# A change to a kernel

A Trainium2 kernel in raw Bass. Each change is traced through the code before it is run; then its result is given, and at the end why.

## The inputs

From the reference program:

~~~python
kernel_name = 'mk_adaln_d1_jaxref_r8_4a8789'
_drawn_inputs = setup_inputs
def setup_inputs(seed: int=0):
    np.random.seed(seed)
    _w = jnp.asarray
    def _L0_attn_setup():
        import jax, jax.numpy as jnp
        import numpy as np
        N_HEAD = 16
        key = jax.random.key(seed)
        k1, k2, k3 = jax.random.split(key, 3)
        B, T, C = (4, 256, 256)
        x = jax.random.normal(k1, (B, T, C), dtype=jnp.float32)
        w_attn = jax.random.normal(k2, (C, 3 * C), dtype=jnp.float32) * (1.0 / np.sqrt(C))
        b_attn = jnp.zeros((3 * C,), dtype=jnp.float32)
        w_proj = jax.random.normal(k3, (C, C), dtype=jnp.float32) * (1.0 / np.sqrt(C))
        b_proj = jnp.zeros((C,), dtype=jnp.float32)
        return {'x': x, 'w_attn': w_attn, 'b_attn': b_attn, 'w_proj': w_proj, 'b_proj': b_proj}
    _L0_attn_in = _L0_attn_setup()
    def _L0_ffn_setup():
        import jax, jax.numpy as jnp
        import numpy as np
        GROUP_SIZE = 64
        def ternary_quant(w_fp32, g=GROUP_SIZE):
            w = w_fp32.astype(jnp.bfloat16)
            w_g = w.reshape(-1, g)
            scale = jnp.clip(jnp.mean(jnp.abs(w_g), axis=-1, keepdims=True), 1e-08, None)
            q = jnp.clip(jnp.round(w_g / scale), -1, 1)
            w_hat = (q * scale).reshape(w.shape)
            return w + jax.lax.stop_gradient(w_hat - w)
        def rms_norm(x):
            eps = jnp.finfo(x.dtype).eps.astype(jnp.float32)
            xf = x.astype(jnp.float32)
            inv = jax.lax.rsqrt(jnp.mean(xf * xf, axis=-1, keepdims=True) + eps)
            return (xf * inv).astype(x.dtype)
        key = jax.random.key(seed)
        k1, k2, k3 = jax.random.split(key, 3)
        B, S, D = (2, 256, 256)
        H = 4 * D
        x = jax.random.normal(k1, (B, S, D), dtype=jnp.float32).astype(jnp.bfloat16)
        w_gate_up = jax.random.normal(k2, (2 * H, D), dtype=jnp.float32) * 0.02
        w_proj = jax.random.normal(k3, (D, H), dtype=jnp.float32) * 0.02
        return {'x': x, 'w_gate_up': w_gate_up, 'w_proj': w_proj}
    _L0_ffn_in = _L0_ffn_setup()
    _L0_c = _w((lambda *s: np.random.randn(*s).astype(np.float32) * 0.05)(4, 256))
    _L0_wmod = _w((lambda *s: np.random.randn(*s).astype(np.float32) * 0.05)(256, 6 * 256) * 256 ** (-0.5))
    _d = {'L0_attn_x': _L0_attn_in['x'], 'L0_attn_w_attn': _L0_attn_in['w_attn'], 'L0_attn_b_attn': _L0_attn_in['b_attn'], 'L0_attn_w_proj': _L0_attn_in['w_proj'], 'L0_attn_b_proj': _L0_attn_in['b_proj'], 'L0_ffn_w_gate_up': _L0_ffn_in['w_gate_up'], 'L0_ffn_w_proj': _L0_ffn_in['w_proj'], 'L0_c': _L0_c, 'L0_wmod': _L0_wmod}
    _x0 = _d['L0_attn_x']
    _d['L0_attn_x'] = jax.random.normal(jax.random.fold_in(jax.random.key(seed), 1), (4, 256, 256), dtype=_x0.dtype)
    del _x0
    return _d
def setup_inputs(seed=0):
    import zlib
    import numpy as np
    out = dict(_drawn_inputs(seed))
    spreads = {'L0_attn_b_attn': (0.0, 0.293), 'L0_attn_b_proj': (0.0, 0.303)}
    factors = {}
    for name, (base, spread) in spreads.items():
        noise = np.random.default_rng([zlib.crc32(name.encode()), seed]).standard_normal(out[name].shape)
        drawn = base * np.exp(spread * noise) if base else spread * noise
        out[name] = jnp.asarray(drawn.astype(out[name].dtype))
    for name, factor in factors.items():
        out[name] = (out[name] * factor).astype(out[name].dtype)
    return out
~~~

## The kernel

This version passes the check below. Parts that the changes do not touch are left out, as marked.

~~~python
from contextlib import ExitStack
import concourse.bass as bass
from concourse import mybir
F32 = mybir.dt.float32
F32R = mybir.dt.float32r
BF16 = mybir.dt.bfloat16
U16 = mybir.dt.uint16
ALU = mybir.AluOpType
ACT = mybir.ActivationFunctionType
AX = mybir.AxisListType
P = 128
BANK = 512
H = 16
LN_EPS = 1e-5
RMS_EPS = 2.0 ** -23
GROUP = 64
MASKED = -1e30
TERMS = [(0, 0), (0, 1), (0, 2), (1, 0), (1, 1), (2, 0)]
SHIFT_PARTS = 2
NU = H // 2
NRING = 3
NX = 2
QCH = 3
def plan(B, HT):
    ok = lambda b: 0 <= b < B
    steps = [("modT",), ("trA", 0), ("modc", 0), ("qk", 0), ("grow",), ("v", 0), ("trA", 1), ("qk", 1), ("modc", 1),
             ("v", 1)]
    steps += [("m", 0, u) for u in range(NU)] + [("maxT", 0), ("trA", 2), ("qk", 2)]
    for i in range(B):
        last = i == B - 1
        for u in range(NU):
            steps.append(("st", i, u))
            if ok(i + 1):
                steps.append(("m", i + 1, u))
            if u == 0 and i >= 1 and ok(i + 2):
                steps.append(("qk", i + 2))
            if u == 2 + 3 * last and ok(i - 1):
                steps.append(("tr2", i - 1))
            if u == 2 and ok(i - 2) and not last:
                steps += [("down", i - 2), ("ss", i - 2)]
            if i == 1 and u in (4, 5):
                steps += [('wT', 2 * u - 4), ('wT', 2 * u - 3)]
            if u == 5 - 2 * last:
                steps.append(("pv", i, 0))
            if u == 3 and last:
                steps += [("down", i - 2), ("ss", i - 2)]
            if i == 2 and u in (0, 1):
                steps.append(("wT", 10 + u))
            if i == 1 and u < 4:
                steps.append(("wT", u))
        gu = [("gu", i - 1, u) for u in range(HT // 2)] if i >= 1 else [None] * 4
        steps += [gu[0], ("pv", i, 1)]
        if ok(i + 2):
            steps.append(("v", i + 2))
        steps.append(gu[1])
        if ok(i + 1):
            steps.append(("maxT", i + 1))
        steps.append(("wo", i))
        if ok(i + 3):
            steps.append(("trA", i + 3))
        wd = [("wT", 8), ("wT", 9)] if i == 1 else [None] * 2
        steps += [wd[0], gu[2], wd[1], gu[3]]
    steps += [("tr2", B - 1), ("down", B - 2), ("gu", B - 1, 0), ("gu", B - 1, 1), ("ss", B - 2)]
    steps += [("gu", B - 1, u) for u in range(2, HT // 2)] + [("down", B - 1), ("last_ss", B - 1)]
    return [s for s in steps if s]
def number(steps, kinds):
    return {s: n for n, s in enumerate(s for s in steps if s[0] in kinds)}
def adaln_block(nc, x, w_attn, b_attn, w_proj, b_proj, w_gate_up, w_down, c, wmod, out):
    B, T, C = x.shape
    D = C // H
    CT = C // P
    QB = T // P
    HID = w_down.shape[1]
    HT = HID // P
    GT = 2 * HT
    GU = HT // 2
    UW = 2 * 3 * P
    SCALE = float(D) ** -0.5
    KS = len(TERMS) * D
    KX = KS + SHIFT_PARTS
    FIRST = {n: sum(range(n + 1, 4)) * D for n in (1, 2, 3)}
    NQ = GT * C + CT * HID
    QW = NQ // QCH
    QG = QW // GROUP
    STEPS_SCALE = GROUP.bit_length() + 1
    LOW_DVE = [(b, u) for b in range(B) for u in range(GU) if b == B - 1 or (b >= 1 and u >= GU // 2)]
    SQ_POOL = [(b, u) for b in range(B - 1) for u in range(GU // 2, GU)]
    SQ_ACT = [(b, u) for b in range(B) for u in range(GU) if (b, u) not in SQ_POOL]
    LOW_POOL = [(b, u) for b in range(B) for u in range(GU) if (b, u) not in LOW_DVE]
    STEPS = plan(B, HT)
    RING = number(STEPS, ("qk", "st", "m", "gu", "last_ss"))
    BANKS = number(STEPS, ("modT", "modc", "grow", "trA", "v", "pv", "wo", "down", "ss", "tr2", "maxT", "wT"))
    scratch = nc.dram_tensor("qk_parts", (2, 3, 2, C, T), BF16, kind="Internal").ap()
    gate_scratch = nc.dram_tensor("gates", (B, 2 * C), F32, kind="Internal").ap()
    ctx = ExitStack()
    with ctx:
        def sb(name, shape, dt=F32):
            return ctx.enter_context(nc.sbuf_tensor(name, shape, dt))
        def sem(name):
            return ctx.enter_context(nc.semaphore(name))
        xs = sb("xs", [P, B, QB, C])
        c_sb = sb("c_sb", [B, C])
        wat = sb("wat", [P, CT, 3 * C])
        wpr = sb("wpr", [P, CT, C])
        bqk_rows = sb("bqk_rows", [2, C])
        bqk_by_channel = sb("bqk_by_channel", [2, C])
        bqk = sb("bqk", [P, CT, 2])
# ... lines 108 to 124 left out
        modc = sb("modc", [P, 8, B])
# ... lines 126 to 131 left out
        hT = sb("hT", [P, CT, T])
        qk32 = sb("qk32", [P, 2 * CT, T])
        qkp = sb("qkp", [P, 3, 2 * CT, T], BF16)
# ... lines 135 to 150 left out
        with ExitStack() as start:
            def early(name, shape, dt=F32):
                return start.enter_context(nc.sbuf_tensor(name, shape, dt))
# ... lines 154 to 165 left out
        U = [ctx.enter_context(nc.psum_tensor(f"U{i}", [P, 2, BANK], F32)) for i in range(NRING)]
        X = [ctx.enter_context(nc.psum_tensor(f"X{i}", [P, BANK], F32)) for i in range(NX)]
# ... lines 168 to 189 left out
        qkhi_ready, wmin_ready, sum_ready = sem("qkhi_ready"), sem("wmin_ready"), sem("sum_ready")
        part_ready, shift_ready, shift_in = (
            sem(n) for n in ("part_ready", "shift_ready", "shift_in"))
        xn2_var, rstd2_ready, xr_ready, x1_ready, xn2_ready, h2lo_ready = (
            sem(n) for n in ("xn2_var", "rstd2_ready", "xr_ready", "x1_ready", "xn2_ready", "h2lo_ready"))
        silu_ready, hhi_ready, hlo_pool, rinv_ready, out_ready, out_sent = (
            sem(n) for n in ("silu_ready", "hhi_ready", "hlo_pool", "rinv_ready",
                             "out_ready", "out_sent"))
        def ring(*step):
            return U[RING[step] % NRING]
        def bank(*step):
            return X[BANKS[step] % NX]
        def frees(*step):
            if step in RING:
                return ring_free[RING[step] % NRING]
            return bank_free[BANKS[step] % NX]
        def filled(eng, *step):
            if step in RING:
                eng.wait_ge(ring_full, RING[step] + 1)
            else:
                eng.wait_ge(bank_full, BANKS[step] + 1)
        def read(eng, *step):
            if step in RING:
                eng.wait_ge(frees(*step), RING[step] // NRING + 1)
            else:
                eng.wait_ge(frees(*step), BANKS[step] // NX + 1)
        def squared(eng, b, u):
            if (b, u) in SQ_POOL:
                eng.wait_ge(sq_pool, SQ_POOL.index((b, u)) + 1)
            else:
                eng.wait_ge(sq_act, SQ_ACT.index((b, u)) + 1)
        def low_split(eng, b, u):
            if (b, u) in LOW_DVE:
                eng.wait_ge(hlo_dve, LOW_DVE.index((b, u)) + 1)
            else:
                eng.wait_ge(hlo_pool, LOW_POOL.index((b, u)) + 1)
        block = ctx.enter_context(nc.Block())
        @block.sync
        def _(sp):
            def load_x(b):
                sp.dma_start(xs[:, b, :, :], x[b].rearrange("(q p) c -> p q c", p=P)).then_inc(x_in[b], 16)
            def load_ternary(i):
                src = (w_gate_up[i * QW // C * P:(i + 1) * QW // C * P, :] if i < QCH - 1 else w_down)
                sp.dma_start(wraw[:, i * QW:(i + 1) * QW].rearrange("p (t n) -> p t n", n=C if i < QCH - 1 else HID),
                             src.rearrange("(t p) n -> p t n", p=P)).then_inc(wraw_in[i], 16)
            wa = w_attn.rearrange("(t p) n -> p t n", p=P)
            load_x(0)
            sp.dma_start(wqk_raw[:, :, :], wa[:, :, 0:2 * C]).then_inc(wqk_in, 16)
            load_x(1)
            sp.dma_start(wat[:, :, 2 * C:3 * C], wa[:, :, 2 * C:3 * C]).then_inc(wv_in, 16)
            sp.dma_start(bv[:, :], b_attn[2 * C:3 * C].unsqueeze(0).to_broadcast([P, C])).then_inc(bv_in, 16)
            load_x(2)
            load_ternary(0)
            load_x(3)
            load_ternary(1)
            sp.dma_start(wpr[:, :, :], w_proj.rearrange("(t p) n -> p t n", p=P)).then_inc(wpr_in, 16)
            sp.dma_start(bpr[:, :], b_proj.unsqueeze(0).to_broadcast([P, C])).then_inc(bpr_in, 16)
            def send_parts(b):
                if b >= 2:
                    sp.wait_ge(stack_in[b % 2], 16 * 6 * (b // 2))
                for i in range(3):
                    if i == 0:
                        sp.wait_ge(qkhi_ready, 2 * CT * (b + 1))
                    else:
                        sp.wait_ge(part_ready, 6 * b + 4 + i)
                    sp.dma_start(scratch[b % 2, i].rearrange("s (t p) n -> p (s t) n", p=P),
                                 qkp[:, i, :, :]).then_inc(parts_out[i], 16)
                    if b <= 1 and i >= 1:
                        read_part(b, i - 1)
                if b <= 1:
                    read_part(b, 2)
            def read_parts(b):
                filled(sp, "st", b - 2, NU - 1)
                for i in range(3):
                    read_part(b, i)
            def read_part(b, i):
                sp.wait_ge(parts_out[i], 16 * (b + 1))
                if b == 1 and i == 0:
                    filled(sp, "modc", 1)
                n = i + 1
                sp.dma_start(qst[b % 2][FIRST[n]:FIRST[n] + n * D, :, :],
                             scratch[b % 2, 0:n, 0].rearrange("i (d h) n -> i d (h n)", h=H)).then_inc(stack_in[b % 2], 16)
                n = 3 - i
                sp.dma_start(kst[b % 2][FIRST[n]:FIRST[n] + n * D, :, :],
                             scratch[b % 2, i:i + 1, 1].rearrange("i (d h) n -> i d (h n)", h=H)
                             .to_broadcast([n, D, H * T])).then_inc(stack_in[b % 2], 16)
            def send_shift(b):
                read(sp, "maxT", b)
                for i in range(SHIFT_PARTS):
                    sp.dma_start(qst[b % 2][KS + i:KS + i + 1, :, :], mparts[:, i, :]).then_inc(shift_in, 16)
            def send_out(b):
                for q in range(QB):
                    sp.wait_ge(out_ready, QB * b + q + 1)
                    sp.dma_start(out[b, q * P:(q + 1) * P, :], ob[:, q, :]).then_inc(out_sent, 16)
            send_parts(0)
            load_ternary(2)
            sp.wait_ge(grow_ready, 1)
            sp.dma_start(gate_scratch[:, :], grow[:, 2, :]).then_inc(gates_out, 16)
            sp.wait_ge(gates_out, 16)
            send_parts(1)
            send_shift(0)
# ... lines 291 to 301 left out
            for b in range(B - 2, B):
                send_out(b)
            sp.wait_ge(out_sent, 16 * QB * B)
        @block.gpsimd
        def _(pool):
# ... lines 307 to 322 left out
            def rsqrt(ready, count, out_, in_, done):
                pool.wait_ge(ready, count)
                nc.gpsimd.tensor_tensor(out_[:, :], in_[:, :], expo[:, :], ALU.pow).then_inc(done, 1)
            def residual(b):
                if b == 0:
                    pool.wait_ge(bpr_in, 16)
                    pool.wait_ge(gate_in, 16)
                if b >= 1:
                    pool.wait_ge(x1_ready, b)
                nc.gpsimd.tensor_tensor(gbp[:, :], gate[:, b, 0, :], bpr[:, :], ALU.mult).then_inc(pool_step, 1)
                pool.wait_ge(pool_step, b + 1)
                for q in range(QB):
                    nc.gpsimd.tensor_tensor(xr[:, q, :], xs[:, b, q, :], gbp[:, :], ALU.add).then_inc(xr_ready, 1)
            def scaled(i):
                mask = wmask[:, i * QW:(i + 1) * QW].rearrange("p (g n) -> p g n", n=GROUP)
                pool.wait_ge(wmask_ready, i + 1)
                nc.gpsimd.tensor_tensor(mask, mask, wscale[:, i * QG:(i + 1) * QG].unsqueeze(2).to_broadcast([P, QG, GROUP]),
                                        ALU.mult).then_inc(wmag_ready, 1)
            def hidden_low(b, u):
                n = GU * b + u
                pool.wait_ge(hhi_ready, n + 1)
                nc.gpsimd.tensor_tensor(hp[:, 1, 2 * u:2 * u + 2, :], hb[:, 2 * u:2 * u + 2, :],
                                        hp[:, 0, 2 * u:2 * u + 2, :].bitcast(F32), ALU.subtract).then_inc(hlo_pool, 1)
            def less_weights(i):
                cols = slice(i * QW, (i + 1) * QW)
                pool.wait_ge(what_ready, i + 1)
                nc.gpsimd.tensor_tensor(wmask[:, cols], wmask[:, cols], wb[:, cols], ALU.subtract)\
                    .then_inc(wmin_ready, 1)
            def plus_weights(i):
                cols = slice(i * QW, (i + 1) * QW)
                pool.wait_ge(wmin_ready, i + 1)
                nc.gpsimd.tensor_tensor(wmask[:, cols], wmask[:, cols], wb[:, cols], ALU.add).then_inc(wq_ready, 1)
            def square_sum(b, u):
                n = GU * b + u
# ... lines 357 to 363 left out
                if u >= 1:
                    nc.gpsimd.tensor_tensor(hsq[:, 0:2, :], hsq[:, 0:2, :], hsq[:, 2 * u:2 * u + 2, :],
                                            ALU.add).then_inc(sum_ready, 1)
                if u == GU - 1:
                    pool.wait_ge(sum_ready, GU * b + u)
                    nc.gpsimd.tensor_tensor(hsq[:, 0, :], hsq[:, 0, :], hsq[:, 1, :], ALU.add).then_inc(sum_ready, 1)
            def inverse_rms(b):
                read(pool, "ss" if b < B - 1 else "last_ss", b)
                nc.gpsimd.tensor_tensor(rinv[:, :], ms[:, :], expo[:, :], ALU.pow).then_inc(rinv_ready, 1)
            def gates():
                sgn, mag, res = grow[:, 0, :], grow[:, 1, :], grow[:, 2, :]
                read(pool, "grow")
                nc.gpsimd.tensor_scalar(sgn, res, 0.0, 2.0, ALU.is_ge, ALU.mult).then_inc(gate_step, 1)
                pool.wait_ge(gate_step, 1)
                nc.gpsimd.tensor_scalar(sgn, sgn, -1.0, None, ALU.add).then_inc(gate_step, 1)
                pool.wait_ge(gate_step, 2)
                nc.gpsimd.tensor_tensor(mag, sgn, res, ALU.mult).then_inc(gate_step, 1)
                pool.wait_ge(gate_step, 3)
                nc.gpsimd.tensor_scalar(mag, mag, 0.25, None, ALU.max).then_inc(gate_step, 1)
                pool.wait_ge(gate_step, 4)
                nc.gpsimd.tensor_tensor(res, sgn, mag, ALU.mult).then_inc(grow_ready, 1)
            def magnitudes(i):
# ... lines 386 to 389 left out
                n = GROUP // 2
                nc.gpsimd.tensor_tensor(sums[:, :, 0:n], mag[:, :, 0:n], mag[:, :, n:2 * n], ALU.add).then_inc(scale_step, 1)
                k = 1
                while n > 1:
                    n //= 2
                    pool.wait_ge(scale_step, STEPS_SCALE * i + k)
                    dst = sums[:, :, 0:n] if n > 1 else wabs[:, gs].unsqueeze(2)
                    nc.gpsimd.tensor_tensor(dst, sums[:, :, 0:n], sums[:, :, n:2 * n], ALU.add).then_inc(scale_step, 1)
                    k += 1
                pool.wait_ge(scale_step, STEPS_SCALE * i + k)
# ... lines 400 to 404 left out
            def rsqrt1(b):
                rsqrt(var_ready, b + 1, rstd, vareps, rstd_ready)
            def rsqrt2(b):
                rsqrt(xn2_var, b + 1, rstd, vareps, rstd2_ready)
# ... lines 409 to 460 left out
        def _(act):
            act.dma_start(c_sb[:, :], c).then_inc(c_in, 16)
            act.dma_start(bqk_rows[:, :], b_attn[0:2 * C].rearrange("(s n) -> s n", s=2)).then_inc(bqk_in, 16)
            act.dma_start(wmod_sb[:, :, 0:2 * C],
                          wmod.rearrange("(t p) n -> p t n", p=P)[:, :, 0:2 * C]).then_inc(wmod_in, 16)
            act.wait_ge(c_in, 16)
            nc.scalar.activation(c_sb[:, :], c_sb[:, :], ACT.Silu).then_inc(csil_ready, 1)
            def by_channel(dst, src, done):
                nc.scalar.activation(dst.rearrange("p (d h) -> p d h", h=H), src.rearrange("p (h d) -> p d h", d=D),
                                     ACT.Copy).then_inc(done, 1)
            act.wait_ge(bqk_in, 16)
            by_channel(bqk_by_channel[:, :], bqk_rows[:, :], bqk_ordered)
            act.dma_start(wmod_sb[:, :, 2 * C:6 * C],
                          wmod.rearrange("(t p) n -> p t n", p=P)[:, :, 2 * C:6 * C]).then_inc(gates_in, 16)
            act.wait_ge(wqk_in, 16)
            for k in range(CT):
                for s in range(2):
                    by_channel(wat[:, k, s * C:(s + 1) * C], wqk_raw[:, k, s * C:(s + 1) * C], wqk_ordered)
            def modulated(step, b, scale, shift, outs):
                filled(act, step, b)
                for t in range(CT):
                    for o in outs:
                        last = nc.scalar.activation(o[:, t, :], bank(step, b)[:, t * T:(t + 1) * T], ACT.Identity,
                                                    scale=modc[:, scale + t, b:b + 1], bias=modc[:, shift + t, b:b + 1])
                last.then_inc(frees(step, b), 1)
            def modulated1(b):
                if b == 0:
                    read(act, "modc", 0)
                else:
                    filled(act, "v", b - 1)
                modulated("trA", b, 2, 0, (hT,))
            def modulated2(b):
                read(act, "modc", 1)
                if b >= 1:
                    filled(act, "gu", b - 1, GU - 1)
                modulated("tr2", b, 6, 4, (h2, h2p[:, 0, :, :]))
            def qk(b):
                filled(act, "qk", b)
                if b == 0:
                    read(act, "modT")
                if b >= 1:
                    act.wait_ge(part_ready, 6 * b)
                    for i in range(3):
                        act.wait_ge(parts_out[i], 16 * b)
                for t in range(2 * CT):
                    nc.scalar.activation(qkp[:, 0, t, :], ring("qk", b)[:, t // CT, (t % CT) * T:(t % CT + 1) * T],
                                         ACT.Identity, bias=bqk[:, t % CT, t // CT:t // CT + 1]).then_inc(qkhi_ready, 1)
            def probabilities(b, u):
                filled(act, "st", b, u)
                if b >= 1:
                    filled(act, "pv", b - 1, u // (NU // CT))
                nc.scalar.activation(probs[:, u, :], ring("st", b, u)[:, :, :].rearrange("p a n -> p (a n)")[:, 0:UW],
                                     ACT.Exp, scale=SCALE).then_inc(frees("st", b, u), 1)
            def silu(b, u):
                filled(act, "gu", b, u)
                n = GU * b + u
                if n >= 2:
                    read(act, "gu", *divmod(n - 2, GU))
                nc.scalar.activation(sg[:, u % 2, :], ring("gu", b, u)[:, 0, :], ACT.Silu).then_inc(silu_ready, 1)
            def hidden_high(b, u):
                read(act, "gu", b, u)
                if b >= 1:
                    filled(act, "ss", b - 1)
                if b == 0:
                    act.wait_ge(wq_ready, QCH)
                hs = slice(2 * u, 2 * u + 2)
                nc.scalar.activation(hp[:, 0, hs, :], hb[:, hs, :], ACT.Copy).then_inc(hhi_ready, 1)
                if (b, u) in SQ_ACT:
                    nc.scalar.activation(hsq[:, hs, :], hb[:, hs, :], ACT.Square).then_inc(sq_act, 1)
            def cast_weights(i):
                cols = slice(i * QW, (i + 1) * QW)
                act.wait_ge(wraw_in[i], 16)
                nc.scalar.activation(wmask[:, cols], wraw[:, cols], ACT.Abs).then_inc(wabs_ready, 1)
                nc.scalar.activation(wb[:, cols], wraw[:, cols], ACT.Copy).then_inc(wb_ready, 1)
            def weight_signs(i):
                cols = slice(i * QW, (i + 1) * QW)
                act.wait_ge(wb_ready, i + 1)
                nc.scalar.activation(wsign[:, cols], wb[:, cols], ACT.Sign).then_inc(wsign_ready, 1)
            def weights(n):
                filled(act, "wT", n)
                src = bank("wT", n)[:, 0:BANK // 2].bitcast(BF16)
                if n < 8:
                    g, t = divmod(n, CT)
                    dst = wguT[:, t, g * BANK:(g + 1) * BANK]
                else:
                    dst = wdnT[:, 2 * (n - 8):2 * (n - 8) + 2, :]
                    src = src.rearrange("p (a n) -> p a n", n=C)
                nc.scalar.activation(dst, src, ACT.Copy).then_inc(frees("wT", n), 1)
            modulated1(0)
            qk(0)
            filled(act, "grow")
            nc.scalar.activation(grow[:, 2, :], bank("grow")[0:B, :], ACT.Copy).then_inc(frees("grow"), 1)
            modulated1(1)
            qk(1)
            for i in range(QCH):
                cast_weights(i)
            weight_signs(0)
            modulated1(2)
            for i in range(1, QCH):
                weight_signs(i)
            qk(2)
            for i in range(B):
                for u in range(NU):
                    probabilities(i, u)
                    if u == 0 and i >= 1 and i + 2 < B:
                        qk(i + 2)
                    late = 2 * (i == B - 1)
                    if u in (late, late + 1) and i >= 2:
                        hidden_high(i - 2, 2 + u - late)
                    if u == 2 + 3 * (i == B - 1) and i >= 1:
                        modulated2(i - 1)
                    if i == 1 and u < 4:
                        weights(u)
                    if i == 1 and u in (4, 5):
                        weights(2 * u - 4)
                        weights(2 * u - 3)
                    if i == 2 and u in (0, 1):
                        weights(10 + u)
                if i + 3 < B:
                    modulated1(i + 3)
                if i >= 1:
                    silu(i - 1, 0)
                    for u in range(1, GU):
                        silu(i - 1, u)
                        if u <= 2:
# ... lines 586 to 597 left out
        def _(dve):
            steps = [0]
            def link(*instructions):
                for ins in instructions:
                    ins.then_inc(dve_step, 1)
                steps[0] += len(instructions)
                dve.wait_ge(dve_step, steps[0])
            def moments(src, ready):
                link(*[nc.vector.bn_stats(bnst[:, q, :], src[:, q, :]) for q in range(QB)])
                link(*[nc.vector.bn_aggr(stat[:, q, :], bnst[:, q, :]) for q in range(QB)])
                nc.vector.tensor_scalar_add(vareps[:, :], stat[:, :, 1], LN_EPS).then_inc(ready, 1)
            def normalized(src, n, rsq, done):
                dve.wait_ge(rsq, n)
                for q in range(QB):
                    nc.vector.tensor_scalar(xn[:, q, :], src[:, q, :], stat[:, q, 0:1], rstd[:, q:q + 1],
                                            ALU.subtract, ALU.mult).then_inc(done, 1)
            def csil_columns():
                filled(dve, "modT")
                nc.vector.tensor_copy(bqk[:, :, :], bank("modT")[:, CT * B:CT * B + 2 * CT].rearrange("p (t s) -> p t s", s=2))
                nc.vector.tensor_copy(csT[:, :, :], bank("modT")[:, 0:CT * B].rearrange("p (t b) -> p t b", b=B))\
                    .then_inc(frees("modT"), 1)
            def modulation(n):
                filled(dve, "modc", n)
                part = bank("modc", n)[:, 0:4 * B].rearrange("p (j b) -> p j b", b=B)
                nc.vector.tensor_copy(modc[:, 4 * n:4 * n + 2, :], part[:, 0:2, :])
                nc.vector.tensor_scalar_add(modc[:, 4 * n + 2:4 * n + 4, :], part[:, 2:4, :], 1.0)\
                    .then_inc(frees("modc", n), 1)
            def threshold(i):
                mag = wmask[:, i * QW:(i + 1) * QW].rearrange("p (g n) -> p g n", n=GROUP)
                thr = wthr[:, i * QG:(i + 1) * QG]
                dve.wait_ge(wthr_ready, i + 1)
                nc.vector.tensor_tensor(mag, mag, thr.unsqueeze(2).to_broadcast([P, QG, GROUP]),
                                        ALU.is_gt).then_inc(wmask_ready, 1)
            def signed(i):
                w = wmask[:, i * QW:(i + 1) * QW]
                dve.wait_ge(wsign_ready, i + 1)
                dve.wait_ge(wmag_ready, i + 1)
                nc.vector.tensor_tensor(w, w, wsign[:, i * QW:(i + 1) * QW], ALU.mult).then_inc(what_ready, 1)
            def layernorm1(b):
                dve.wait_ge(x_in[b], 16)
                if b >= 1:
                    filled(dve, "trA", b - 1)
                if b >= 4:
                    filled(dve, "tr2", b - 4)
                moments(xs[:, b, :, :], var_ready)
                normalized(xs[:, b, :, :], b + 1, rstd_ready, xn_ready)
            def values(b):
# ... lines 645 to 649 left out
                else:
                    filled(dve, "pv", b - 2, CT - 1)
                for kb in range(QB):
                    dst = vz[b % 2][:, kb, :, :].rearrange("p (j a) n -> p j (a n)", a=2)
                    src = bank("v", b)[:, kb * C:(kb + 1) * C].rearrange("p (j a n) -> p j a n", a=2, n=D)
                    bias = bv[:, :].rearrange("p (j a n) -> p j a n", a=2, n=D)
                    for a in range(2):
                        last = nc.vector.tensor_tensor(dst[:, :, 48 * a:48 * a + D], src[:, :, a, :], bias[:, :, a, :],
                                                       ALU.add)
                last.then_inc(frees("v", b), 1)
            def part(b, n):
                if n == 0:
                    filled(dve, "qk", b)
                    for t in range(2 * CT):
                        dve.wait_ge(qkhi_ready, 2 * CT * b + CT * (t // CT + 1))
                        ins = nc.vector.scalar_tensor_tensor(
                            qk32[:, t, :], ring("qk", b)[:, t // CT, (t % CT) * T:(t % CT + 1) * T],
                            bqk[:, t % CT, t // CT:t // CT + 1], qkp[:, 0, t, :], ALU.add, ALU.subtract)
                        ins.then_inc(part_ready if t < 2 * CT - 1 else frees("qk", b), 1)
                elif n == 1:
                    read(dve, "qk", b)
                    dve.wait_ge(part_ready, 6 * b + 3)
                    nc.vector.tensor_copy(qkp[:, 1, :, :], qk32[:, :, :]).then_inc(part_ready, 2)
                else:
                    dve.wait_ge(part_ready, 6 * b + 5)
                    nc.vector.tensor_tensor(qkp[:, 2, :, :], qk32[:, :, :], qkp[:, 1, :, :], ALU.subtract)\
                        .then_inc(part_ready, 1)
            def maxima(b, u):
                filled(dve, "m", b, u)
                if b >= 1 and u == 0:
                    filled(dve, "maxT", b - 1)
                r = ring("m", b, u)
                nc.vector.tensor_reduce(nmax[:, 1, 2 * u:2 * u + 2], r[:, 0, :].rearrange("p (h n) -> p h n", n=T),
                                        axis=AX.X, op=ALU.max, negate=True)
                nc.vector.tensor_reduce(nmax[:, 0, 2 * u:2 * u + 2], r[:, 1, 0:2 * P].rearrange("p (h n) -> p h n", n=P),
                                        axis=AX.X, op=ALU.max, negate=True).then_inc(frees("m", b, u), 1)
            def shifts(b):
                filled(dve, "maxT", b)
                if b >= 1:
                    dve.wait_ge(shift_in, 16 * SHIFT_PARTS * b)
                m = bank("maxT", b)[0:H, 0:T]
                nc.vector.tensor_copy(mparts[:, 0, :], m).then_inc(shift_ready, 1)
                dve.wait_ge(shift_ready, b + 1)
                nc.vector.tensor_tensor(mparts[:, 1, :], m, mparts[:, 0, :], ALU.subtract).then_inc(frees("maxT", b), 1)
            def y(b, t):
                filled(dve, "pv", b, t)
                if b >= 1 and t == 0:
                    filled(dve, "wo", b - 1)
                link(nc.vector.reciprocal(rden[:, :], bank("pv", b, t)[:, T:2 * T]))
                nc.vector.tensor_tensor(yT[:, t, :], bank("pv", b, t)[:, 0:T], rden[:, :], ALU.mult)\
                    .then_inc(frees("pv", b, t), 1)
                read(dve, "pv", b, t)
            def add_attention(b):
                dve.wait_ge(gate_in, 16)
                filled(dve, "wo", b)
                last = [nc.vector.tensor_tensor(att[:, q, :], bank("wo", b)[:, q * C:(q + 1) * C], gate[:, b, 0, :],
                                                ALU.mult) for q in range(QB)][-1]
                last.then_inc(frees("wo", b), 1)
                read(dve, "wo", b)
                dve.wait_ge(xr_ready, QB * (b + 1))
                nc.vector.tensor_tensor(x1[b % 2][:, :, :], att[:, :, :], xr[:, :, :], ALU.add).then_inc(x1_ready, 1)
            def moments2(b):
                dve.wait_ge(x1_ready, b + 1)
                moments(x1[b % 2], xn2_var)
            def normalized2(b):
                filled(dve, "trA", min(b + 3, B - 1))
                normalized(x1[b % 2], b + 1, rstd2_ready, xn2_ready)
            def h2_low(b):
                read(dve, "tr2", b)
                nc.vector.tensor_tensor(h2p[:, 1, :, :], h2[:, :, :], h2p[:, 0, :, :].bitcast(F32), ALU.subtract)\
                    .then_inc(h2lo_ready, 1)
            def hidden_low(b, u):
                dve.wait_ge(hhi_ready, GU * b + u + 1)
                nc.vector.tensor_tensor(hp[:, 1, 2 * u:2 * u + 2, :], hb[:, 2 * u:2 * u + 2, :],
                                        hp[:, 0, 2 * u:2 * u + 2, :].bitcast(F32), ALU.subtract).then_inc(hlo_dve, 1)
            def hidden(b, u):
                if b == 0:
                    dve.wait_ge(wq_ready, 2)
                dve.wait_ge(silu_ready, GU * b + u + 1)
                if b >= 1:
                    squared(dve, b - 1, u)
                    low_split(dve, b - 1, u)
                nc.vector.tensor_tensor(hb[:, 2 * u:2 * u + 2, :].rearrange("p a n -> p (a n)"), sg[:, u % 2, :],
                                        ring("gu", b, u)[:, 1, :], ALU.mult).then_inc(frees("gu", b, u), 1)
            def mean_square(b):
                step = ("ss" if b < B - 1 else "last_ss", b)
                filled(dve, *step)
                sums = bank(*step) if b < B - 1 else ring(*step)[:, 0, :]
                nc.vector.tensor_scalar(ms[:, :], sums[:, 0:QB], 1.0 / HID, RMS_EPS, ALU.mult, ALU.add)\
                    .then_inc(frees(*step), 1)
            def output(b):
                filled(dve, "down", b)
                dve.wait_ge(rinv_ready, b + 1)
                link(*[nc.vector.scalar_tensor_tensor(att[:, q, :], bank("down", b)[:, q * C:(q + 1) * C],
                                                      rinv[:, q:q + 1], gate[:, b, 1, :], ALU.mult, ALU.mult)
                       for q in range(QB - 1)])
                nc.vector.scalar_tensor_tensor(att[:, QB - 1, :], bank("down", b)[:, (QB - 1) * C:QB * C],
                                               rinv[:, QB - 1:QB], gate[:, b, 1, :], ALU.mult, ALU.mult)\
                    .then_inc(frees("down", b), 1)
                if b >= 1:
                    dve.wait_ge(out_sent, 16 * QB * b)
                for q in range(QB):
                    if q == QB - 1:
                        read(dve, "down", b)
                    nc.vector.tensor_tensor(ob[:, q, :], att[:, q, :], x1[b % 2][:, q, :], ALU.add).then_inc(out_ready, 1)
            layernorm1(0)
            csil_columns()
# ... lines 757 to 759 left out
                part(0, n)
            values(0)
            layernorm1(2)
            modulation(1)
            for n in range(3):
                part(1, n)
            values(1)
            for u in range(NU):
                maxima(0, u)
            shifts(0)
            layernorm1(3)
            threshold(0)
            part(2, 0)
            for i in range(B):
                a, m, f, d = i + 2 < B, i + 1 < B, i >= 1, i >= 2
                for u in range(NU):
                    if u == 3 and d and m:
                        mean_square(i - 2)
                    if m:
                        maxima(i + 1, u)
                    if i == 0 and u == 3:
                        signed(0)
                    if i == 0 and u == 5:
                        threshold(1)
                    if a and u == 1 and i >= 1:
                        part(i + 2, 0)
                    if a and u in (2, 3):
                        part(i + 2, u - 1)
                    if i == 1 and u == 3:
                        threshold(2)
                    if u == 3 and not m:
                        y(i, 0)
                    if u == 3 and d:
                        if not m:
                            mean_square(i - 2)
                        output(i - 2)
                    if u == 4:
# ... lines 797 to 838 left out
        def _(pe):
            mm = nc.tensor.matmul
            def mod_transposed():
                pe.wait_ge(const_ready, 8)
                pe.wait_ge(csil_ready, 1)
                pe.wait_ge(bqk_ordered, 1)
                for t in range(CT):
                    nc.tensor.transpose(bank("modT")[:, t * B:(t + 1) * B], c_sb[:, t * P:(t + 1) * P], ident[0:B, 0:B])
                for t in range(CT):
                    last = nc.tensor.transpose(bank("modT")[:, CT * B + 2 * t:CT * B + 2 * t + 2], bqk_by_channel[:, t * P:(t + 1) * P],
                                               ident[0:2, 0:2])
                return last
# ... lines 851 to 863 left out
            def gate_rows():
                pe.wait_ge(gates_in, 16)
                for n, j in enumerate((2, 5)):
                    for k in range(CT):
                        last = mm(bank("grow")[0:B, n * C:(n + 1) * C], csT[:, k, :], wmod_sb[:, k, j * C:(j + 1) * C],
                                  start=(k == 0), stop=(k == CT - 1))
                return last
            def transposed(step, b):
                pe.wait_ge(xn_ready if step == "trA" else xn2_ready, QB * (b + 1))
                for t in range(CT):
                    for q in range(QB):
                        last = nc.tensor.transpose(bank(step, b)[:, t * T + q * P:t * T + (q + 1) * P],
                                                   xn[:, q, t * P:(t + 1) * P], ident[:, :])
                return last
            def q_and_k(b):
                read(pe, "trA", b)
                if b == 0:
                    pe.wait_ge(wqk_ordered, 2 * CT)
                for s in range(2):
                    for t in range(CT):
                        for k in range(CT):
                            last = mm(ring("qk", b)[:, s, t * T:(t + 1) * T], wat[:, k, s * C + t * P:s * C + (t + 1) * P], hT[:, k, :],
                                      start=(k == 0), stop=(k == CT - 1))
                return last
            def v(b):
                if b == 0:
                    pe.wait_ge(wv_in, 16)
                for q in range(QB):
                    for k in range(CT):
                        last = mm(bank("v", b)[:, q * C:(q + 1) * C], hT[:, k, q * P:(q + 1) * P], wat[:, k, 2 * C:3 * C],
                                  start=(k == 0), stop=(k == CT - 1))
                return last
            def scores(b, u):
                q_, k_, r = qst[b % 2], kst[b % 2], ring("m", b, u)
# ... lines 898 to 908 left out
            def maxima(b):
                read(pe, "m", b, NU - 1)
                for q in range(QB):
                    last = nc.tensor.transpose(bank("maxT", b)[0:H, q * P:(q + 1) * P], nmax[:, q, :], ident[:, :])
                return last
# ... lines 914 to 945 left out
            def projection(b):
                for t in range(CT):
                    read(pe, "pv", b, t)
                if b == 0:
                    pe.wait_ge(wpr_in, 16)
                for q in range(QB):
                    for k in range(CT):
                        last = mm(bank("wo", b)[:, q * C:(q + 1) * C], yT[:, k, q * P:(q + 1) * P], wpr[:, k, :],
                                  start=(k == 0), stop=(k == CT - 1))
                return last
            def gate_up(b, u):
                pe.wait_ge(h2lo_ready, b + 1)
                if b == 0 and u == 0:
                    for n in (6, 7):
                        read(pe, "wT", n)
                for g in range(2):
                    for i in range(2):
                        col = g * HID + (2 * u + i) * P
                        for n in range(2 * CT):
                            last = mm(ring("gu", b, u)[:, g, i * T:(i + 1) * T], wguT[:, n % CT, col:col + P],
                                      h2p[:, n // CT, n % CT, :], start=(n == 0), stop=(n == 2 * CT - 1))
                return last
            def down(b):
                if b == 0:
                    for n in (10, 11):
# ... lines 971 to 982 left out
            def squares(b):
                tiles = (0,) if b < B - 1 else (0, 1, HT - 2, HT - 1)
                sums = bank("ss", b) if b < B - 1 else ring("last_ss", b)[:, 0, :]
                pe.wait_ge(sum_ready, GU * (b + 1) if b < B - 1 else GU * b + GU - 2)
                if b == B - 1:
                    squared(pe, b, GU - 1)
                for q in range(QB):
                    for i in tiles:
                        last = mm(sums[:, q:q + 1], hsq[:, i, q * P:(q + 1) * P], onescol[:, :],
                                  start=(i == 0), stop=(i == tiles[-1]))
                return last
            def weights(n):
                for i in range(4):
                    if n < 8:
                        g, t = divmod(n, CT)
                        src = (4 * g + i) * C + t * P
                        pe.wait_ge(wq_ready, 1 if g < 2 else 2)
                    else:
                        src = GT * C + (i % 2) * HID + (2 * (n - 8) + i // 2) * P
                        pe.wait_ge(wq_ready, QCH)
                    last = nc.tensor.transpose(bank("wT", n)[:, 0:BANK // 2].bitcast(BF16)[:, i * P:(i + 1) * P],
                                               wmask[:, src:src + P], ident16[:, :])
                return last
            run = {"modT": mod_transposed, "modc": mod_columns, "grow": gate_rows,
                   "trA": lambda b: transposed("trA", b), "tr2": lambda b: transposed("tr2", b), "qk": q_and_k,
                   "v": v, "m": scores, "maxT": maxima, "st": shifted_scores, "pv": weighted_values,
                   "wo": projection, "gu": gate_up, "down": down, "ss": squares, "last_ss": squares, "wT": weights}
            def take(step):
                if step in RING:
                    if RING[step] >= NRING:
                        pe.wait_ge(ring_free[RING[step] % NRING], RING[step] // NRING)
                    run[step[0]](*step[1:]).then_inc(ring_full, 1)
                else:
                    if BANKS[step] >= NX:
                        pe.wait_ge(bank_free[BANKS[step] % NX], BANKS[step] // NX)
                    run[step[0]](*step[1:]).then_inc(bank_full, 1)
            for step in STEPS[:-1]:
                take(step)
INS = ["L0_attn_x", "L0_attn_w_attn", "L0_attn_b_attn", "L0_attn_w_proj", "L0_attn_b_proj",
       "L0_ffn_w_gate_up", "L0_ffn_w_proj", "L0_c", "L0_wmod"]
def kernel(**inputs):
# ... lines 1024 to 1029 left out
    for name in INS:
        a = np.ascontiguousarray(inputs[name])
        arrays[f"in_{name}"] = a
        args.append(nc.dram_tensor(f"in_{name}", a.shape, mb.dt.from_np(a.dtype), kind="ExternalInput").ap())
    shape = arrays["in_L0_attn_x"].shape
    args.append(nc.dram_tensor("out_x", shape, mb.dt.float32, kind="ExternalOutput").ap())
# ... lines 1036 to 1039 left out
~~~

## The check

Each version is built for the chip and then run in the instruction-level simulator with its race detector on. The run must end, and the outputs must be finite and agree with the reference within bounds. A version can fail by a data race, a semaphore race, a deadlock, NaN or inf, wrong values, a read of memory that it has not written, or a refusal by the build. The simulator fills memory that was never written with NaN and refuses most reads of bytes that still belong to an earlier tile.

## Change 1, to the kernel above

~~~diff
--- before.py
+++ after.py
@@ -25,15 +25,15 @@
     ok = lambda b: 0 <= b < B
     steps = [("modT",), ("trA", 0), ("modc", 0), ("qk", 0), ("grow",), ("v", 0), ("trA", 1), ("qk", 1), ("modc", 1),
              ("v", 1)]
-    steps += [("m", 0, u) for u in range(NU)] + [("maxT", 0), ("trA", 2), ("qk", 2)]
+    steps += [("m", 0, u) for u in range(NU)] + [("maxT", 0), ("trA", 2)]
     for i in range(B):
         last = i == B - 1
         for u in range(NU):
             steps.append(("st", i, u))
             if ok(i + 1):
                 steps.append(("m", i + 1, u))
-            if u == 0 and i >= 1 and ok(i + 2):
-                steps.append(("qk", i + 2))
+            if u == 0 and ok(i + 2):
+                steps += [("q", i + 2), ("k", i + 2)]
             if u == 2 + 3 * last and ok(i - 1):
                 steps.append(("tr2", i - 1))
             if u == 2 and ok(i - 2) and not last:
@@ -87,9 +87,10 @@
     SQ_POOL = [(b, u) for b in range(B - 1) for u in range(GU // 2, GU)]
     SQ_ACT = [(b, u) for b in range(B) for u in range(GU) if (b, u) not in SQ_POOL]
     LOW_POOL = [(b, u) for b in range(B) for u in range(GU) if (b, u) not in LOW_DVE]
+    PARTS = [sum(5 if n < 2 else 4 for n in range(b)) for b in range(B + 1)]
     STEPS = plan(B, HT)
     RING = number(STEPS, ("qk", "st", "m", "gu", "last_ss"))
-    BANKS = number(STEPS, ("modT", "modc", "grow", "trA", "v", "pv", "wo", "down", "ss", "tr2", "maxT", "wT"))
+    BANKS = number(STEPS, ("modT", "modc", "grow", "q", "k", "trA", "v", "pv", "wo", "down", "ss", "tr2", "maxT", "wT"))
     scratch = nc.dram_tensor("qk_parts", (2, 3, 2, C, T), BF16, kind="Internal").ap()
     gate_scratch = nc.dram_tensor("gates", (B, 2 * C), F32, kind="Internal").ap()
     ctx = ExitStack()
@@ -218,6 +219,10 @@
                 eng.wait_ge(sq_pool, SQ_POOL.index((b, u)) + 1)
             else:
                 eng.wait_ge(sq_act, SQ_ACT.index((b, u)) + 1)
+        def qk_step(b, s):
+            return ("qk", b) if b < 2 else ("qk"[s], b)
+        def qk_bank(b, s):
+            return ring("qk", b)[:, s, :] if b < 2 else bank("qk"[s], b)
         def low_split(eng, b, u):
             if (b, u) in LOW_DVE:
                 eng.wait_ge(hlo_dve, LOW_DVE.index((b, u)) + 1)
@@ -251,7 +256,7 @@
                     if i == 0:
                         sp.wait_ge(qkhi_ready, 2 * CT * (b + 1))
                     else:
-                        sp.wait_ge(part_ready, 6 * b + 4 + i)
+                        sp.wait_ge(part_ready, PARTS[b + 1] - 2 + i)
                     sp.dma_start(scratch[b % 2, i].rearrange("s (t p) n -> p (s t) n", p=P),
                                  qkp[:, i, :, :]).then_inc(parts_out[i], 16)
                     if b <= 1 and i >= 1:
@@ -495,16 +500,17 @@
                     filled(act, "gu", b - 1, GU - 1)
                 modulated("tr2", b, 6, 4, (h2, h2p[:, 0, :, :]))
             def qk(b):
-                filled(act, "qk", b)
                 if b == 0:
                     read(act, "modT")
                 if b >= 1:
-                    act.wait_ge(part_ready, 6 * b)
+                    act.wait_ge(part_ready, PARTS[b])
                     for i in range(3):
                         act.wait_ge(parts_out[i], 16 * b)
-                for t in range(2 * CT):
-                    nc.scalar.activation(qkp[:, 0, t, :], ring("qk", b)[:, t // CT, (t % CT) * T:(t % CT + 1) * T],
-                                         ACT.Identity, bias=bqk[:, t % CT, t // CT:t // CT + 1]).then_inc(qkhi_ready, 1)
+                for s in range(2):
+                    filled(act, *qk_step(b, s))
+                    for t in range(CT):
+                        nc.scalar.activation(qkp[:, 0, s * CT + t, :], qk_bank(b, s)[:, t * T:(t + 1) * T], ACT.Identity,
+                                             bias=bqk[:, t, s:s + 1]).then_inc(qkhi_ready, 1)
             def probabilities(b, u):
                 filled(act, "st", b, u)
                 if b >= 1:
@@ -558,11 +564,10 @@
             modulated1(2)
             for i in range(1, QCH):
                 weight_signs(i)
-            qk(2)
             for i in range(B):
                 for u in range(NU):
                     probabilities(i, u)
-                    if u == 0 and i >= 1 and i + 2 < B:
+                    if u == 0 and i + 2 < B:
                         qk(i + 2)
                     late = 2 * (i == B - 1)
                     if u in (late, late + 1) and i >= 2:
@@ -659,19 +664,24 @@
                 last.then_inc(frees("v", b), 1)
             def part(b, n):
                 if n == 0:
-                    filled(dve, "qk", b)
-                    for t in range(2 * CT):
-                        dve.wait_ge(qkhi_ready, 2 * CT * b + CT * (t // CT + 1))
-                        ins = nc.vector.scalar_tensor_tensor(
-                            qk32[:, t, :], ring("qk", b)[:, t // CT, (t % CT) * T:(t % CT + 1) * T],
-                            bqk[:, t % CT, t // CT:t // CT + 1], qkp[:, 0, t, :], ALU.add, ALU.subtract)
-                        ins.then_inc(part_ready if t < 2 * CT - 1 else frees("qk", b), 1)
+                    for s in range(2):
+                        filled(dve, *qk_step(b, s))
+                        dve.wait_ge(qkhi_ready, CT * (2 * b + s + 1))
+                        ins = [nc.vector.scalar_tensor_tensor(
+                            qk32[:, s * CT + t, :], qk_bank(b, s)[:, t * T:(t + 1) * T], bqk[:, t, s:s + 1],
+                            qkp[:, 0, s * CT + t, :], ALU.add, ALU.subtract) for t in range(CT)]
+                        ins[0].then_inc(part_ready, 1)
+                        if b < 2 and s == 0:
+                            ins[1].then_inc(part_ready, 1)
+                        else:
+                            ins[1].then_inc(frees(*qk_step(b, s)), 1)
                 elif n == 1:
-                    read(dve, "qk", b)
-                    dve.wait_ge(part_ready, 6 * b + 3)
-                    nc.vector.tensor_copy(qkp[:, 1, :, :], qk32[:, :, :]).then_inc(part_ready, 2)
+                    for s in range(2):
+                        read(dve, *qk_step(b, s))
+                    dve.wait_ge(part_ready, PARTS[b] + (3 if b < 2 else 2))
+                    nc.vector.tensor_copy(qkp[:, 1, :, :], qk32[:, :, :]).then_inc(part_ready, 1)
                 else:
-                    dve.wait_ge(part_ready, 6 * b + 5)
+                    dve.wait_ge(part_ready, PARTS[b + 1] - 1)
                     nc.vector.tensor_tensor(qkp[:, 2, :, :], qk32[:, :, :], qkp[:, 1, :, :], ALU.subtract)\
                         .then_inc(part_ready, 1)
             def maxima(b, u):
@@ -769,7 +779,6 @@
             shifts(0)
             layernorm1(3)
             threshold(0)
-            part(2, 0)
             for i in range(B):
                 a, m, f, d = i + 2 < B, i + 1 < B, i >= 1, i >= 2
                 for u in range(NU):
@@ -781,7 +790,7 @@
                         signed(0)
                     if i == 0 and u == 5:
                         threshold(1)
-                    if a and u == 1 and i >= 1:
+                    if a and u == 1:
                         part(i + 2, 0)
                     if a and u in (2, 3):
                         part(i + 2, u - 1)
@@ -875,14 +884,14 @@
                         last = nc.tensor.transpose(bank(step, b)[:, t * T + q * P:t * T + (q + 1) * P],
                                                    xn[:, q, t * P:(t + 1) * P], ident[:, :])
                 return last
-            def q_and_k(b):
+            def q_and_k(which, b):
                 read(pe, "trA", b)
                 if b == 0:
                     pe.wait_ge(wqk_ordered, 2 * CT)
-                for s in range(2):
+                for s in range(2) if which == "qk" else ["qk".index(which)]:
                     for t in range(CT):
                         for k in range(CT):
-                            last = mm(ring("qk", b)[:, s, t * T:(t + 1) * T], wat[:, k, s * C + t * P:s * C + (t + 1) * P], hT[:, k, :],
+                            last = mm(qk_bank(b, s)[:, t * T:(t + 1) * T], wat[:, k, s * C + t * P:s * C + (t + 1) * P], hT[:, k, :],
                                       start=(k == 0), stop=(k == CT - 1))
                 return last
             def v(b):
@@ -1004,7 +1013,8 @@
                                                wmask[:, src:src + P], ident16[:, :])
                 return last
             run = {"modT": mod_transposed, "modc": mod_columns, "grow": gate_rows,
-                   "trA": lambda b: transposed("trA", b), "tr2": lambda b: transposed("tr2", b), "qk": q_and_k,
+                   "trA": lambda b: transposed("trA", b), "tr2": lambda b: transposed("tr2", b), "qk": lambda b: q_and_k("qk", b),
+                   "q": lambda b: q_and_k("q", b), "k": lambda b: q_and_k("k", b),
                    "v": v, "m": scores, "maxT": maxima, "st": shifted_scores, "pv": weighted_values,
                    "wo": projection, "gu": gate_up, "down": down, "ss": squares, "last_ss": squares, "wT": weights}
             def take(step):
~~~

### Trace

1. The hunks, in diff order.
   - `plan`: `("qk", 2)` leaves the prologue. At `u == 0`, for i = 0 and 1, `("q", i + 2), ("k", i + 2)` replace `("qk", i + 2)`.
   - `PARTS` is new, and `BANKS` gains kinds q and k, so batches 2 and 3 use X banks instead of U slots.
   - Helpers `qk_step` and `qk_bank` are added.
   - `send_parts` waits on `PARTS`.
   - The Scalar engine's `qk` runs per half s, and the prologue call `qk(2)` goes.
   - The Vector engine's `part` runs per half with new `part_ready` counts. The prologue `part(2, 0)` goes and the loop condition loses `i >= 1`.
   - PE: `q_and_k(which, b)` and the `run` table.

2. `PARTS` for B = 4 is [0, 5, 10, 14, 18].
   For b < 2, s = 0 gives two `part_ready` increments and s = 1 gives one; its second instruction frees the U slot. Then n = 1 and n = 2 give one each, total 5.
   For b >= 2, each half gives one increment plus one bank free, then one and one, total 4.
   The n = 1 wait is `PARTS[b] + 3` (b < 2) or `+ 2`: all the first-stage increments. The n = 2 wait `PARTS[b + 1] - 1` is after the copy. In `send_parts`, i = 1 waits `PARTS[b+1] - 1` and i = 2 waits `PARTS[b+1]`. The counts agree, and only the Vector engine increments, in its own order.

3. Do the Scalar and Vector engines collide in a PSUM bank? The Vector engine waits `qkhi_ready >= CT * (2 * b + s + 1)`: for b = 2, 10 then 12. The Scalar engine has then completed both tiles of that half. While the Vector engine reads half 0, the Scalar engine may read half 1, which is a different bank: `[:, s, :]` of U for b < 2, or consecutive BANKS numbers, hence different parity, for q and k. Closed by that wait.

4. Are shapes legal? q and k each write CT*T = 512 fp32 columns, one whole X bank, in two matmul groups on disjoint 256-column ranges. Each group finishes its k loop before the next starts, so clearing the bank's written bits harms no open sum; the PSUM page of the Trainium skill says a first matmul clears bits, not data. No conflict here.

5. BANKS numbers, from `plan`: modT 0, trA0 1, modc0 2, grow 3, v0 4, trA1 5, modc1 6, v1 7, maxT0 8, trA2 9, q2 10, k2 11, pv(0,0) 12, pv(0,1) 13, v2 14, maxT1 15, wo0 16, trA3 17, q3 18, k3 19. At i = 1, u = 0, the line `if i == 1 and u < 4: steps.append(("wT", u))` then gives wT0 20, and u = 1 gives wT1 21.

6. Trip i = 0. PE order: st(0,0), m(1,0), q2, k2, st(0,1), m(1,1).
   q2 needs maxT0 freed by `shifts(0)`, which precedes the loop. k2 needs trA2 freed by `modulated1(2)`, also before the loop.
   The next X user is pv(0,0), at u = 5, and needs q2 freed. The Vector engine frees it in `part(2, 0)` at u = 1, after `maxima(1, 1)`; m(1,1) comes before pv(0,0) on PE. The Scalar engine does `probabilities(0, 0)`, then `qk(2)`, whose `part_ready >= 10` is met by `part(1, 2)`. So this trip goes through on the printed lines.

7. Trip i = 1. The PE order by `plan` is st(1,0), m(2,0), q3, k3, wT0, st(1,1), m(2,1), wT1.
   q3 (18) needs wo0 (16) freed. Before the change wT0 sat two places after wo0 and needed the same free at nearly the same position, so this need is not new. k3 (19) needs trA3 freed by `modulated1(3)`, which the Scalar engine runs before `probabilities(1, 0)`.

8. What does wT0 wait on now? `take` does `pe.wait_ge(bank_free[BANKS[step] % NX], BANKS[step] // NX)`: for 20, `bank_free[0] >= 10`. The even occupants 0, 2, ..., 18 number ten, each freed once, so the tenth increment has to be q3's. Who gives it? Only `ins[1].then_inc(frees(*qk_step(b, s)), 1)` in `part(3, 0)` for s = 0, on the Vector engine.

9. When does the Vector engine reach `part(3, 0)`? In its loop at i = 1, a = (3 < 4) and m = (2 < 4) hold. At u = 0 it runs `maxima(2, 0)`, whose m(2,0) is issued before q3. At u = 1 the line `if m: maxima(i + 1, u)` comes before `if a and u == 1: part(i + 2, 0)`. So `maxima(2, 1)` comes first, with `filled(dve, "m", 2, 1)`, which waits for `ring_full >= RING + 1` of that step.

10. Can m(2,1) have been filled? `ring_full` rises only in PE's `take`, once per ring step in program order. m(2,1) follows wT0 in STEPS, and PE stands at the wT0 wait. The cycle is PE at wT0 → q3's bank freed by `part(3, 0)` → `maxima(2, 1)` ahead of it on the Vector engine → m(2,1) on PE after wT0. Could another engine lift it? The Scalar engine's `qk(3)` reads q3 and k3 but increments only `qkhi_ready`; it never frees that bank. No slack comes from NX either, since there are two banks and k3 holds the other.

11. Was the old version free of this? Its qk 3 sat in a U slot. wT0 then needed only wo0. The next ring steps after qk3 were st(1,1) and m(2,1), whose slots were those of st(1,0) and m(2,0), so m(2,1) could be filled before `part(3, 0)`. The change moved the held storage onto the two-bank rotation with wT0 in between.

12. Remaining places. hT is rewritten by `modulated1(3)` only after `filled(act, "v", 2)`, and v2 follows q2 and k2 on PE, so that read is safe. The `qkp` reuse in `qk(2)` is held by `parts_out >= 32`. The left-out lines of sp, `values`, `scores` and the Vector loop after u == 4 are not judged; none of them lies on the cycle, whose every wait is printed.

13. Weighing: counts, banks and shapes close, while the cycle of steps 8 to 10 is fixed by program order on two engines and holds on every schedule. The forecast is a deadlock in block i = 1, with PE waiting to start wT0 and the Vector engine waiting for m(2,1).

Verdict before the run: it deadlocks (chance of passing: 3 in 100).

### Result

The version deadlocked.

~~~text
DeadlockException: Deadlock detected!
simulate(): machine quiescent with 15 timeline(s) still parked — deadlock:
  Core 0: PE waits for ACT, ACT waits for PE.
  Core 0: PE is stuck at I-1663 (EventSemaphore, just before kernel.py:1012): bank_free0 (Sem129) is 9 and must be >= 10. ACT I-495 (Activation, kernel.py:554) would add 1, but ACT is stuck at it; 18 more instructions would add to it.
  Core 0: ACT is stuc
~~~

## Trying a fix

Steps 8 to 10 found this fault: PE stands at wT0 because `bank_free0` is 9 and must be 10, q3's missing free. ACT at kernel.py:554 is parked in `weights(0)`. wT0 must follow m(2,1); the message is cut there.

~~~diff
--- before.py
+++ after.py
@@ -47,6 +47,6 @@
             if i == 2 and u in (0, 1):
                 steps.append(("wT", 10 + u))
-            if i == 1 and u < 4:
-                steps.append(("wT", u))
+            if i == 1 and 1 <= u < 4:
+                steps += [("wT", n) for n in ((0, 1) if u == 1 else (u,))]
         gu = [("gu", i - 1, u) for u in range(HT // 2)] if i >= 1 else [None] * 4
         steps += [gu[0], ("pv", i, 1)]
~~~

m(2,1) uses the slot freed by `probabilities(1, 0)`, so it fills before wT0. The Vector engine then reaches `part(3, 0)` and frees both q3 and k3, which wT0 and wT1 need. The order wT0, wT1, tr2(0) and every bank number stay the same, matching the Scalar engine's order. The remaining risk is a later fault that the deadlock hid, likely in the left-out Vector or sync lines. Chance of passing: 88 in 100.

The patched version passed the check.

The pass confirms that placing wT0 after m(2,1) cures the deadlock; the patched version was not run on a chip. Q and K stay on the X banks. wT0 gives up its earlier place, and the Scalar engine still takes `weights(0)` before `probabilities(1, 1)`. "wT0 must follow m(2,1)" is too strong: by the printed lines, `part(3, 0)` ahead of `maxima(2, 1)` would also break the cycle.

## Why change 1 failed

The rule comes from the code: PE takes `STEPS` in order, and a bank step waits for the free of the step two places earlier. In the original kernel qk 3 sat in a U slot, so wT0 needed only wo0. The same waits would hang a chip (not run); the Trainium skill's hang-debugging page lists unsatisfiable semaphore waits as a cause.

The trace in hindsight. Steps 8 to 10 decided it and hold: wT0's wait takes in q3's free, and that free stands behind m(2,1). Step 6's claim that trip i = 0 goes through is borne out, since q2's free is among the nine counted. Step 11 recounts too: in the old numbering wo0 is 14 and wT0 16. No step on the cycle rested on left-out lines or a guess. The pass of the patched version found no fault in the counts of step 2, the bank sharing of step 3 or the reuse of step 12.

To carry over. When a step moves from one rotating set of buffers to another, renumber the set it joins and, for that step and each later step on the set, find who frees the slot's previous holder. Then check that neither that free nor anything queued ahead of it on its engine needs, directly or through another engine, something the producer issues after the waiting step.
